# A change to a kernel

A Trainium2 kernel in raw Bass. Each change is traced through the code before it is run; then its result is given, and at the end why.

## The inputs

From the reference program:

~~~python
kernel_name = 'mk_decoder_postln_d1_seqx_r4_7557f7'
~~~

The reference program's inputs, by name, type and shape:

~~~text
x: float32 [16, 128, 1024]
ctx_4096: float32 [16, 128, 1024]
L0_attn_w_q: float32 [1024, 1024]
L0_attn_w_k: float32 [1024, 1024]
L0_attn_w_v: float32 [1024, 1024]
L0_attn_w_out: float32 [1024, 1024]
L0_xattn_weight: float32 [128, 128, 3]
L0_ffn_w_gate: float32 [2752, 1024]
L0_ffn_w_up: float32 [2752, 1024]
L0_ffn_w_down: float32 [1024, 2752]
~~~

## The kernel

This version passes the check below. Parts that the changes do not touch are left out, as marked.

~~~python
from contextlib import ExitStack
import numpy as np
import concourse.bass as bass
from concourse import mybir
P = 128
B, S, D = 16, 128, 1024
H, HD = 16, 64
KT = D // P
I = 2752
IT = -(-I // P)
HALF = 512
WCH = 16
CW = D * I // WCH // P
WPB = 8
PASS = 3 * WCH // WPB
PITCH = 1032
# ... lines 17 to 22 stand in the diff
F32 = mybir.dt.float32
BF16 = mybir.dt.bfloat16
F16 = mybir.dt.float16
# ... lines 26 to 28 left out
AX_X = mybir.AxisListType.X
RADD = bass.bass_isa.ReduceOp.add
RMAX = bass.bass_isa.ReduceOp.max
# ... lines 32 to 34 left out
def apart(eng):
    eng.nop(nofuse=True)
class Steps:
    def __init__(self, eng, sem):
        self.eng, self.sem, self.start, self.turn, self.n = eng, sem, 0, 0, 0
    def done(self, ins):
        ins.then_inc(self.sem, 1)
        self.n += 1
        return self.n
    def wait(self, n):
        self.eng.wait_ge(self.sem, self.start + self.turn + n)
    def loop(self, turn, per):
        self.start, self.turn, self.n, self.per = self.start + self.n, turn * per, 0, per
    def end_loop(self, turns, name):
        if self.n != self.per:
# ... lines 50 to 60 stand in the diff
            return stack.enter_context(nc.sbuf_tensor(name, shape, dt))
        def sem(name):
            return stack.enter_context(nc.semaphore(name))
        ps = stack.enter_context(nc.psum_tensor("ps", [P, 8, HALF], F32))
# ... lines 65 to 79 left out
        down8 = w8[:, 2 * KT * I:2 * KT * I + IT * D].rearrange("p (k n) -> p k n", k=IT)
        over_qkv = [(2 * KT * I + IT * D) // 4]
        over_out = [3 * KT * D]
# ... lines 83 to 96 stand in the diff
        silu = over(over_out, 2 * HALF).rearrange("p (a n) -> p a n", a=2)
        if over_qkv[0] > 3 * KT * D or over_out[0] > 4 * KT * D:
            raise ValueError("phase 2 buffers do not fit over the weights")
# ... lines 100 to 107 left out
        x_in = sb("x_in", [P, D], F32)
        parts = sb("parts", [P, 2, D], F16)
        xT = sb("xT", [P, 2, KT, P], F16)
        xfit = sb("xfit", [P, 8], F32)
        undo = sb("undo", [P, 3, 2], F32)
        rope_c = sb("rope_c", [P, HALF], F32)
        rope_s = sb("rope_s", [P, HALF], F32)
# ... lines 115 to 126 left out
        rstd = sb("rstd", [P, 2], F32)
        ctx9 = sb("ctx9", [P, 9, P], F32)
# ... lines 129 to 137 stand in the diff
        abs_part = sb("abs_part", [P, 3 * WCH], F32)
        abs_sum = sb("abs_sum", [P, 4], F32)
# ... lines 140 to 148 stand in the diff
        hscale = sb("hscale", [P, 4], F32)
        stats2 = sb("stats2", [P, 2, 6], F32)
# ... lines 151 to 164 left out
        parts_ready = sem("parts_ready")
# ... lines 166 to 174 left out
        sims_ready = sem("sims_ready")
        sims_stored = sem("sims_stored")
# ... lines 177 to 179 left out
        pj_free = [sem("pj_free0"), sem("pj_free1")]
        roped = sem("roped")
# ... lines 182 to 192 left out
        abs_done = sem("abs_done")
        abs_summed = sem("abs_summed")
# ... lines 195 to 209 stand in the diff
        hs_ready = sem("hs_ready")
        h_rounded = sem("h_rounded")
        hq_ready = sem("hq_ready")
        trh_full = [sem("trh_full0"), sem("trh_full1")]
        trh_free = [sem("trh_free0"), sem("trh_free1")]
# ... lines 215 to 226 left out
        def pj_out(b):
            return 4 * B - 1 if isinstance(b, int) and b == B - 1 else b * 4 + 6
        def o_parts(b):
            return 2 * B if isinstance(b, int) and b == B - 1 else b * 2 + 3
        PJ, TR, SC, OB = 0, 2, 4, 6
        TH, AC = 4, 6
# ... lines 233 to 249 left out
        def _(sp):
            for dst, src in ((idf[:], ident), (cosb[:], cos), (sinb[:], sin.rearrange("p (e i) -> p e i", e=2)),
                             (maskb[:], causal)):
                sp.dma_start(dst, src).then_inc(const_in, 16)
            sp.dma_start(x_in[:], x[0]).then_inc(x_loaded, 16)
            for m, w in enumerate((wqT, wkT, wvT, woT)):
# ... lines 256 to 258 left out
                        .then_inc(w_in[m][h], 16)
                if m == 1:
# ... lines 261 to 271 stand in the diff
                    idx = b * WPB + c if mode == "sum" else (b - PASS) * WPB + c
                    sp.dma_start(wch[:, c % 2], w_ffn[bass.ds(idx, 1)].rearrange("o p n -> p (o n)")) \
# ... lines 274 to 283 left out
                if has_next2:
                    sp.wait_ge(parts_ready, b * 2 + 2)
                    sp.dma_start(x_in[:], x[bass.ds(b + 2, 1)].rearrange("o s d -> s (o d)")).then_inc(x_loaded, 16)
                sp.wait_ge(ctx_squared, b)
                sp.wait_ge(ctx_mult, b)
                row = ctx[bass.ds(b, 1)].rearrange("o (p j) c -> p (o j) c", j=8)
# ... lines 290 to 297 left out
                if not has_next:
# ... lines 299 to 305 left out
                    for lo, hi in ((0, 7), (7, 14), (14, IT - 1)):
                        sp.dma_start(down8[:, lo:hi].bitcast(U8), src_t[:, lo:hi]).then_inc(ffn_in, 16)
                    sp.dma_start(down8[0:I - full, IT - 1].bitcast(U8), src[full:I]).then_inc(ffn_in, 16)
                if has_next and not has_next2:
# ... lines 310 to 318 stand in the diff
                            w_store(c - 2)
                        w_load(c)
                    if mode == "cut":
                        w_store(WPB - 2)
                        w_store(WPB - 1)
                if first:
# ... lines 325 to 344 stand in the diff
                sp.dma_start(out[bass.ds(i, 1)].rearrange("o s d -> s (o d)"), y[:]).then_inc(out_stored, 16)
            turn2(0, True)
            with sp.Fori(1, B - 2) as i:
                turn2(i, True)
            turn2(B - 2, False)
            turn2(B - 1, False)
            sp.wait_ge(out_stored, 16 * B)
        @block.tensor
        def _(pe):
            def transposes(pair, tiles, first_wait=None):
                for w in range(2):
                    pe.wait_ge(tr_free[w], pair)
                    for t in range(4):
                        ins = nc.tensor.transpose(ps[:, TR + w, t * P:(t + 1) * P], tiles[4 * w + t], idf[:])
                    ins.then_inc(tr_full[w], 1)
            def parts_T(pair, cut):
                pe.wait_ge(parts_ready, cut)
                for w in range(2):
                    pe.wait_ge(tr_free[w], pair)
                    bank = ps[:, TR + w].bitcast(F16)
                    for t in range(KT):
                        ins = nc.tensor.transpose(bank[:, t * P:(t + 1) * P], parts[:, w, t * P:(t + 1) * P], idh[:])
                    ins.then_inc(tr_full[w], 1)
            def product(bank, partsT, weights, half):
                for t in range(KT):
                    for a, w in ((0, 0), (0, 1), (1, 0)):
                        ins = nc.tensor.matmul(ps[:, bank], partsT[:, a, t], weights[:, t, w, half * HALF:(half + 1) * HALF],
                                               start=(t == 0 and a + w == 0), stop=(t == KT - 1 and a == 1))
                return ins
            def qkv(n, j):
                m, half = ((0, 0), (1, 0), (0, 1), (1, 1), (2, 0), (2, 1))[j]
                if j == 0:
                    for w in range(2):
# ... lines 378 to 403 stand in the diff
                if not (isinstance(uses, int) and uses == 0):
                    pe.wait_ge(pair_free[1], uses)
                bank = ps[:, 2].bitcast(BF16)
                for t in range(KT):
                    ins = nc.tensor.transpose(bank[:, t * P:(t + 1) * P], xq[:, t * P:(t + 1) * P], idb[:])
                ins.then_inc(pair_full[1], 1)
            def first_qkv(m):
                for half in range(2):
                    pe.wait_ge(tr_free[half], 1)
                    if m:
                        pe.wait_ge(pj_free[half], m)
                for t in range(KT):
                    pe.wait_ge(w_split, KT * m + t + 1)
                    for half in range(2):
                        for a, w in ((0, 0), (0, 1), (1, 0)):
                            ins = nc.tensor.matmul(ps[:, PJ + half], xT[:, a, t], w_parts[:, m, t, w, half * HALF:(half + 1) * HALF],
# ... lines 420 to 422 left out
            def turn(b, mode, has_next, has_next2):
# ... lines 424 to 429 left out
                def scores(u):
# ... lines 431 to 433 left out
                    for t in range(4):
                        for r in range(2):
                            ins = nc.tensor.matmul(ps[:, SC + r, t * P:(t + 1) * P], qkT[64 * r:64 * r + 64, 0, t],
                                                   qkT[64 * r:64 * r + 64, 1, t], start=True, stop=True)
                    ins.then_inc(scores_full, 1)
# ... lines 439 to 441 left out
                def pv(u):
                    for w in range(2):
                        pe.wait_ge(tr_free[w], tr_pair(b, 2 + u) + 1)
                    for c in range(2):
                        pe.wait_ge(pj_free[c], pj_uses(b, 4 + c) + 1)
                    pe.wait_ge(o_ready, b * 2 + u)
                    for r in range(2):
                        for t in range(4):
                            h = 2 * t + r
# ... lines 451 to 479 stand in the diff
                parts_T(tr_pair(b, 4), o_parts(b))
                proj(5)
                for w in range(2):
                    pe.wait_ge(tr_free[w], tr_pair(b, 4) + 1)
                if isinstance(b, int) and b == 0:
# ... lines 485 to 487 left out
                for c in range(2):
                    pe.wait_ge(pj_free[c], pj_out(b))
                    product(PJ + c, oT, w_parts[:, 3], c).then_inc(pj_full[c], 1)
# ... lines 491 to 500 left out
            def turn2(i, has_next):
                pe.wait_ge(pair_free[1], i * 4 + 1)
                for c, (at, n) in enumerate(CHUNKS):
                    w = c % 2
                    pe.wait_ge(pair_free[w], i * 4 + (1 + c // 2))
                    apart(pe)
                    for a, w8m in enumerate((gate8, up8)):
                        for t in range(KT):
# ... lines 509 to 519 stand in the diff
                    w = u % 2
                    if not (isinstance(i, int) and i == 0 and u < 2):
                        pe.wait_ge(trh_free[w], i * 2 + u // 2)
                    pe.wait_ge(hq_ready, i * 4 + HQ_NEEDS[u])
                    bank = ps[:, TH + w].bitcast(BF16)
                    for t in range(lo, hi):
                        ins = nc.tensor.transpose(bank[:, (t - lo) * P:(t - lo + 1) * P], hq[:, t * P:(t + 1) * P], idb[:])
                    ins.then_inc(trh_full[w], 1)
                if not (isinstance(i, int) and i == 0):
                    pe.wait_ge(acc_free, i)
                for t in range(IT):
                    if t in (0, 12):
                        for w in range(2):
                            pe.wait_ge(trh_free[w], i * 2 + (1 if t == 0 else 2))
# ... lines 534 to 548 left out
        def _(act):
# ... lines 550 to 555 left out
            def high_x(n, cuts):
                act.wait_ge(x_scale, n + 1)
                act.wait_ge(tr_full[1], cuts)
                nc.scalar.mul(parts[:, 0], x_in[:], xfit[:, 4:5]).then_inc(parts_high, 1)
            def v_chunk(n, c):
                act.wait_ge(pj_full[c], pj_uses(n, 4 + c) + 1)
                act.wait_ge(pv_full, n * 2)
                nc.scalar.mul(v[:, c * HALF:(c + 1) * HALF], ps[:, PJ + c], FOLD).then_inc(pj_free[c], 1)
            def round_x(n):
                act.wait_ge(xs_ready, n + 1)
                nc.scalar.activation(xrnd, x2n, ACT.Identity, scale=xscale[:, 0:1], bias=magic[:, 0:1]) \
                    .then_inc(x_rounded, 1)
            def high_w(n):
                m, t = n // KT, n % KT
                act.wait_ge(w_scale, m + 1)
# ... lines 571 to 576 stand in the diff
                        high_w(3 * KT + t)
                def abs_chunk(c):
                    if mode == "sum":
                        act.wait_ge(wch_loaded[c % 2], b * (16 * WPB // 2) + 16 * (c // 2 + 1))
                        nc.scalar.activation(wch[:, c % 2], wch[:, c % 2], ACT.Abs,
                                             accum_out=abs_part[:, bass.ds(b * WPB + c, 1)]).then_inc(wch_free[c % 2], 1)
                def exps(u):
                    for r in range(2):
                        act.wait_ge(max_ready, b * 4 + (2 * u + r + 1))
                        for t in range(4):
                            h = 8 * u + 2 * t + r
                            ins = nc.scalar.activation(prob[:, r, t], prob[:, r, t], ACT.Exp, scale=undo[:, 0, 0:1],
# ... lines 589 to 619 stand in the diff
                    act.wait_ge(w_split, 4 * KT)
# ... lines 621 to 623 left out
                if has_next:
# ... lines 625 to 643 left out
            for n in range(4 * KT):
# ... lines 645 to 650 left out
                if n == 3 * KT + 1:
                    v_chunk(0, 0)
                    v_chunk(0, 1)
                    low_out(1, xT[:, 1])
            turns(act, turn)
            def turn2(i, has_next):
                for c, (at, n) in enumerate(CHUNKS):
                    w = c % 2
# ... lines 659 to 664 stand in the diff
                                         scale=hscale[:, 0:1], bias=magic[:, 0:1]).then_inc(h_rounded, 1)
                if has_next:
                    round_x(i + 1)
            turn2(0, True)
            with act.Fori(1, B - 1) as i:
# ... lines 670 to 672 left out
        def _(dve):
            st = Steps(dve, dve_steps)
            def copy_bank0(pair, dst):
                dve.wait_ge(tr_full[0], pair + 1)
                nc.vector.tensor_copy(dst, ps[:, TR].rearrange("p (t n) -> p t n", t=4)).then_inc(tr_free[0], 1)
# ... lines 678 to 694 left out
            def power(dst, src):
                return nc.vector.tensor_scalar(dst.bitcast(U32), src.bitcast(U32), 0x7F800000, None, ALU.bitwise_and)
# ... lines 697 to 731 left out
            def scale_steps(src):
                s = st.done(nc.vector.tensor_reduce(amax[:, 0:1], src, AX_X, ALU.max, apply_absolute_value=True))
                st.wait(s)
                s = st.done(nc.vector.tensor_scalar(amax[:, 1:2], amax[:, 0:1], EPS_Q, None, ALU.max))
                st.wait(s)
                st.done(nc.vector.tensor_scalar(amax[:, 3:4], amax[:, 1:2], 1.0 / 127.0, None, ALU.mult))
                s = st.done(nc.vector.reciprocal(amax[:, 2:3], amax[:, 1:2]))
                st.wait(s)
            def norm_sums(buf):
                for c in range(2):
                    s = st.done(nc.vector.bn_stats(stats2[:, c], buf[:, c * HALF:(c + 1) * HALF]))
                st.wait(s)
                apart(dve)
                s = st.done(nc.vector.bn_aggr(mv2[:], stats2[:].rearrange("p a b -> p (a b)")))
                st.wait(s)
                nc.vector.tensor_scalar(rstd2[:, 0:1], mv2[:, 1:2], EPS_LN, None, ALU.add).then_inc(var2_ready, 1)
# ... lines 748 to 764 stand in the diff
                st.wait(st.done(norm_out(x2n, norms)))
                scale_steps(x2n)
                nc.vector.tensor_scalar(xscale[:, 0:1], amax[:, 2:3], 127.0, None, ALU.mult)
                nc.vector.tensor_scalar(xscale[:, 1:3], wsc[:, 0:2], amax[:, 3:4], None, ALU.mult).then_inc(xs_ready, 1)
            def integers_x(n):
                dve.wait_ge(x_rounded, n + 1)
                nc.vector.tensor_scalar(xq, xrnd, MAGIC, 127.0, ALU.subtract, ALU.min).then_inc(xq_ready, 1)
# ... lines 772 to 775 left out
            def split_w(m, tiles):
                for t in tiles:
                    n = KT * m + t
                    high, low = w_parts[:, m, t, 0], w_parts[:, m, t, 1]
# ... lines 780 to 787 left out
            def turn(b, mode, has_next, has_next2):
# ... lines 789 to 808 left out
                def mask_max(u):
                    dve.wait_ge(scores_full, b * 2 + (u + 1))
                    dve.wait_ge(tr_full[1], b * 6 if u == 0 else tr_pair(b, 2) + 1)
                    for r in range(2):
                        n = b * 4 + (2 * u + r + 1)
                        nc.vector.tensor_tensor(prob[:, r], ps[:, SC + r].rearrange("p (t n) -> p t n", t=4),
                                                maskb[:].unsqueeze(1).broadcast_to([P, 4, P]), ALU.min).then_inc(scores_free, 1)
                        dve.wait_ge(scores_free, n)
                        s = st.done(nc.vector.tensor_reduce(negmax[:, r], prob[:, r], AX_X, ALU.max))
                        st.wait(s)
                        nc.vector.tensor_scalar(negmax[:, r], negmax[:, r], undo[:, 0, 0:1], -1.0, ALU.mult, ALU.mult) \
                            .then_inc(max_ready, 1)
                def normalise(u):
                    dve.wait_ge(pv_full, b * 2 + (u + 1))
                    s = st.done(nc.vector.reciprocal(rinv[:, 8 * u:8 * u + 8], rowsum[:, 8 * u:8 * u + 8]))
                    st.wait(s)
                    if u == 0:
                        dve.wait_ge(tr_full[1], b * 6 + 1)
                    nc.vector.tensor_tensor(o[:, u * HALF:(u + 1) * HALF].rearrange("p (h d) -> p h d", d=HD),
# ... lines 828 to 871 stand in the diff
                cut_chunk(2)
                if has_next:
                    rope(b + 1, 3)
                normalise(1)
                split_wo(7)
# ... lines 877 to 892 stand in the diff
                    x_undo(2)
# ... lines 894 to 896 left out
                for c in range(2):
                    if c == 1 and not has_next:
                        xqT_out(0)
                    dve.wait_ge(pj_full[c], pj_out(b) + 1)
                    half = xres[:, c * HALF:(c + 1) * HALF]
                    nc.vector.scalar_tensor_tensor(out=half, in0=ps[:, PJ + c], scalar=undo[:, 0, 1:2], in1=half,
                                                   op0=ALU.mult, op1=ALU.add).then_inc(pj_free[c], 1)
                    dve.wait_ge(pj_free[c], pj_out(b) + 1)
# ... lines 905 to 978 left out
            st.wait(st.done(nc.vector.tensor_tensor(undo[:, 0, 1:2], xfit[:, 7:8], wboth[:, 1:2], ALU.mult)))
            turns(dve, turn, st, thresholds, DVE_TURN)
            def turn2(i, has_next):
                def h_max(c):
                    at, n = CHUNKS[c]
                    dve.wait_ge(pair_free[c % 2], i * 4 + (2 + c // 2))
                    return st.done(nc.vector.tensor_reduce(hmax[:, c:c + 1], hbuf[:, at:at + n], AX_X, ALU.max,
                                                           apply_absolute_value=True))
                for c, (at, n) in enumerate(CHUNKS):
                    w = c % 2
                    dve.wait_ge(silu_ready, i * len(CHUNKS) + (c + 1))
                    nc.vector.scalar_tensor_tensor(out=hbuf[:, at:at + n], in0=ps[:, 2 * w + 1, 0:n], scalar=xscale[:, 2:3],
# ... lines 991 to 996 stand in the diff
                st.wait(s)
                scale_steps(hmax[:, 0:len(CHUNKS)])
                nc.vector.tensor_scalar(hscale[:, 0:1], amax[:, 2:3], 127.0, None, ALU.mult).then_inc(hs_ready, 1)
                dve.wait_ge(hs_ready, i + 1)
                nc.vector.tensor_scalar(hscale[:, 1:2], amax[:, 3:4], wsc[:, 2:3], None, ALU.mult)
                for a in (1, 3):
                    s = st.done(nc.vector.tensor_scalar(hquarter(a), hquarter(a), hscale[:, 0:1], MAGIC, ALU.mult, ALU.add))
                for a in range(4):
                    if a % 2 == 0:
                        dve.wait_ge(h_rounded, i * 2 + (a // 2 + 1))
                    elif a == 1:
                        st.wait(s)
# ... lines 1009 to 1037 left out
        def _(pool):
            st = Steps(pool, pool_steps)
            def rope_add(n, j):
                pool.wait_ge(pj_free[j % 2], pj_uses(n, j) + 1)
                if isinstance(n, int) and n == 0:
                    dst = (q, k)[j // 2][:, j % 2 * HALF:(j % 2 + 1) * HALF]
                else:
                    dst = (q, k)[j % 2][:, j // 2 * HALF:(j // 2 + 1) * HALF]
                    pool.wait_ge(tr_full[j % 2], tr_pair(n - 1, j // 2) + 1)
                nc.gpsimd.tensor_tensor(dst, rope_c[:], rope_s[:], ALU.add).then_inc(roped, 1)
# ... lines 1048 to 1059 left out
            def rstd_out(n):
                pool.wait_ge(var2_ready, n)
                nc.gpsimd.tensor_tensor(rstd2[:, 1:2], rstd2[:, 0:1], expo[:, 0, 0:1], ALU.pow).then_inc(rstd2_ready, 1)
            def copy_x2(n):
                pool.wait_ge(xs_ready, n + 1)
                apart(pool)
                nc.gpsimd.tensor_copy(x2c[:], x2n).then_inc(x2_copied, 1)
            def turn(b, mode, has_next, has_next2):
# ... lines 1068 to 1070 left out
                else:
                    for w in range(2):
                        pool.wait_ge(pj_full[w], pj_uses(B - 1, 5) + 1)
                    pool.wait_ge(rstd_ready, b)
                    st.wait(st.done(nc.gpsimd.memset(down8[64:P, IT - 1], 0.0)))
                    nc.gpsimd.memset(x1p[:, 0:1], 0.0).then_inc(set_up2, 1)
                    nc.gpsimd.memset(x1p[:, D + 1:D + 2], 0.0).then_inc(set_up2, 1)
                pool.wait_ge(ctx_loaded, b * 32 + 32)
                pool.wait_ge(norms_ready, b + 1)
# ... lines 1080 to 1093 stand in the diff
                s = st.done(nc.gpsimd.tensor_tensor(inv[:, 0:9], floor[:, 0:9], expo[:, 0], ALU.pow))
                st.wait(s)
# ... lines 1096 to 1116 stand in the diff
                pool.wait_ge(abs_done, 1)
                nc.gpsimd.partition_all_reduce(abs_all[:, 0:3], abs_sum[:, 0:3], P, RADD).then_inc(abs_summed, 1)
# ... lines 1119 to 1130 left out
            pool.wait_ge(pj_full[1], pj_out(B - 1) + 1)
# ... lines 1132 to 1139 left out
def kernel(x, ctx_4096, L0_attn_w_q, L0_attn_w_k, L0_attn_w_v, L0_attn_w_out, L0_xattn_weight, L0_ffn_w_gate,
           L0_ffn_w_up, L0_ffn_w_down):
    import concourse.bacc as bacc
    from concourse.bass_utils import run_bass_kernel_spmd
    inv_freq = (np.float32(1.0) / np.float32(10000.0) ** (np.arange(0, HD, 2, dtype=np.float32) / np.float32(HD)))
# ... lines 1145 to 1154 stand in the diff
        "wqT": np.ascontiguousarray(np.asarray(L0_attn_w_q).T),
        "wkT": np.ascontiguousarray(np.asarray(L0_attn_w_k).T),
        "wvT": np.ascontiguousarray(np.asarray(L0_attn_w_v).T),
        "woT": np.ascontiguousarray(np.asarray(L0_attn_w_out).T),
        "w_ffn": np.concatenate([np.ascontiguousarray(np.asarray(w).T).reshape(WCH, P, CW)
                                 for w in (L0_ffn_w_gate, L0_ffn_w_up, L0_ffn_w_down)]),
        "conv_w": np.ascontiguousarray(np.asarray(L0_xattn_weight).transpose(1, 2, 0)),
        "cos": np.repeat(np.cos(angle).astype(np.float32), 2, axis=-1),
# ... lines 1163 to 1169 stand in the diff
    out = nc.dram_tensor("out", (B, S, D), F32, kind="ExternalOutput").ap()
    decoder(nc, *given, out)
    return run_bass_kernel_spmd(nc, [arrays], core_ids=[0]).results[0]["out"]
~~~

## The check

Each version is built for the chip and then run in the instruction-level simulator with its race detector on. The run must end, and the outputs must be finite and agree with the reference within bounds. A version can fail by a data race, a semaphore race, a deadlock, NaN or inf, wrong values, a read of memory that it has not written, or a refusal by the build. The simulator fills memory that was never written with NaN and refuses most reads of bytes that still belong to an earlier tile. The race detector takes semaphore waits and drains, with what follows from them, as order. Queue order serves between TensorE's matmuls and transposes, except in the row-tile case below; on another engine it does not order a compute instruction's write after an earlier compute instruction's read, whatever the distance. It also counts as data races, when nothing orders them, two engines on one PSUM bank and 32-partition quadrant, reads included; two matmuls from different row tiles of one tiling mode into one bank and quadrant; and two Pool instructions in which different Q7 cores both read or both write the same 16 partitions, the cores being counted from each operand's start partition. A wait on an engine's compute instruction covers its earlier compute instructions. Most reads of SBUF or PSUM bytes last written under another tensor's name are refused, padding included.

## Change 1, to the kernel above

~~~diff
--- before.py
+++ after.py
@@ -17,6 +17,7 @@
 MAGIC = 12582912.0
 FIT = 2.0 ** 14
 FOLD = 2.0 ** -21
+GROW = 2.0 ** 10
 EPS_LN, EPS_Q, EPS_COS = 1e-5, 1e-5, 1e-8
 ALU = mybir.AluOpType
 ACT = mybir.ActivationFunctionType
@@ -50,11 +51,11 @@
             raise ValueError(f"{name}: {self.n} steps in a turn, {self.per} said")
         self.start, self.turn, self.n = self.start + turns * self.per, 0, 0
 DVE_TURN = {"sum": 17, "cut": 27, "plain": 17}
-POOL_TURN = {"sum": 10, "cut": 10, "plain": 10}
+POOL_TURN = {"sum": 5, "cut": 5, "plain": 5}
 DVE_TURN2 = 23
-def decoder(nc, x, ctx, wqT, wkT, wvT, woT, w_ffn, conv_w, cos, sin, causal, ident, select, out):
+def decoder(nc, x, ctx, wqT, wkT, wvT, woT, w_ffn, conv_w, cos, sin, causal, ident, out):
     x1_dram = nc.dram_tensor("x1_scratch", (B, S, D), F32, kind="Internal").ap()
-    sim_dram = nc.dram_tensor("sim_scratch", (B, 3, 3, PITCH), BF16, kind="Internal").ap()
+    sim_dram = nc.dram_tensor("sim_scratch", (B, 3, PITCH), F32, kind="Internal").ap()
     tern_dram = nc.dram_tensor("ternary_scratch", (3 * WCH, P, CW), U8, kind="Internal").ap()
     with ExitStack() as stack:
         def sb(name, shape, dt):
@@ -83,14 +84,12 @@
         def over(area, words):
             area[0] += words
             return weights[:].rearrange("p j n -> p (j n)")[:, area[0] - words:area[0]]
-        prodG = over(over_qkv, 3 * D).rearrange("p (k n) -> p k n", k=3)
+        convG = over(over_qkv, 4 * D).rearrange("p (j n) -> p j n", j=4)
+        conv_parts = convG[:, 0:3].rearrange("p j n -> p (j n)").bitcast(F16).rearrange("p (k a n) -> p k a n", k=3, a=2)
         x1p = over(over_qkv, D + 2)
         x2n = over(over_qkv, D)
-        xrnd = over(over_qkv, D)
-        xq = over(over_qkv, D // 2).bitcast(BF16)
         xqT = over(over_qkv, D // 2).bitcast(BF16).rearrange("p (t n) -> p t n", n=P)
-        convw = over(over_qkv, 3 * P).rearrange("p (k n) -> p k n", k=3)
-        selb = over(over_qkv, 3 * P // 2)[0:9].bitcast(BF16).rearrange("p (k n) -> p k n", k=3)
+        convw_parts = over(over_qkv, 3 * P).bitcast(F16).rearrange("p (a k n) -> p a k n", a=2, k=3)
         hbuf = over(over_out, I)
         hq = over(over_out, IT * P // 2).bitcast(BF16)
         hT = over(over_out, IT * P // 2).bitcast(BF16).rearrange("p (t n) -> p t n", n=P)
@@ -129,9 +128,9 @@
         sq = sb("sq", [P, 9, P], F32)
         nsq = sb("nsq", [P, 9], F32)
         dot = sb("dot", [P, 8], F32)
-        simw = sb("simw", [P, 8, 16], F32)
-        simp = sb("simp", [P, 3, 2, 8], BF16)
-        zrow = sb("zrow", [P, 4], BF16)
+        simw = sb("simw", [P, 3, 16], F32)
+        cosines = sb("cosines", [P, 2, 8], F32)
+        zrow = sb("zrow", [P, 1], F32)
         wch = sb("wch", [P, 2, CW], F32)
         below = sb("below", [P, CW], FP8)
         tern = sb("tern", [P, 2, CW], FP8)
@@ -140,9 +139,12 @@
         abs_all = sb("abs_all", [P, 4], F32)
         thr_all = sb("thr_all", [P, PASS], F32)
         thr = sb("thr", [P, 2], F32)
-        sims = wch[0:9, 0, 0:D // 2].bitcast(BF16)
-        self32 = wch[0:9, 1, 0:3 * P].rearrange("p (k n) -> p k n", k=3)
+        sims = [wch[:, 0, 0:D], wch[:, 1, 0:D], x_in[:]]
+        convw = rope_s[:, 0:3 * P]
+        xq = rope_c[:].bitcast(BF16)
+        xrnd = xT[:].rearrange("p a t n -> p (a t n)").bitcast(F32)
         x2c, y = q, k
+        cfit = sb("cfit", [P, 5], F32)
         hmax = sb("hmax", [P, 8], F32)
         amax = sb("amax", [P, 4], F32)
         xscale = sb("xscale", [P, 4], F32)
@@ -195,15 +197,19 @@
         tern_stored = [sem("tern_stored0"), sem("tern_stored1")]
         dve_steps, pool_steps = sem("dve_steps"), sem("pool_steps")
         ffn_in = sem("ffn_in")
-        const2_in = sem("const2_in")
+        convw_in = sem("convw_in")
         set_up2 = sem("set_up2")
         padded = sem("padded")
         x1_loaded = sem("x1_loaded")
         sims_loaded = sem("sims_loaded")
         pair_full = [sem("pair_full0"), sem("pair_full1")]
         pair_free = [sem("pair_free0"), sem("pair_free1")]
-        spread_full = sem("spread_full")
+        conv_max = sem("conv_max")
+        conv_max_all = sem("conv_max_all")
+        convw_ready = sem("convw_ready")
         weighed = sem("weighed")
+        conv_high = sem("conv_high")
+        conv_ready = sem("conv_ready")
         acc_full = sem("acc_full")
         acc_free = sem("acc_free")
         silu_ready = sem("silu_ready")
@@ -261,11 +267,15 @@
                     sp.wait_ge(parts_ready, 1)
                     sp.dma_start(x_in[:], x[1]).then_inc(x_loaded, 16)
             sp.wait_ge(set_up, 3)
-            for part in range(3):
-                sp.dma_start(sim_dram[:, part, 0, 0:1], zrow[0:B, 0:1], allow_slow_non_contiguous=True).then_inc(sims_stored, 16)
+            sp.dma_start(sim_dram[:, 0, 0:1], zrow[0:B], allow_slow_non_contiguous=True).then_inc(sims_stored, 16)
+            def load_sims(n):
+                for kk in range(3):
+                    for row in range(3):
+                        lo, hi = (-(-max(P * r - kk, 0) // 3) for r in (row, row + 1))
+                        sp.dma_start(sims[kk][lo:hi], sim_dram[bass.ds(n, 1), row, 0:D].broadcast_to([hi - lo, D])) \
+                            .then_inc(sims_loaded, 16)
             def load_x1(n):
                 sp.dma_start(x1p[:, 1:D + 1], x1_dram[bass.ds(n, 1)].rearrange("o s d -> s (o d)")).then_inc(x1_loaded, 16)
-                sp.dma_start(sims, sim_dram[bass.ds(n, 1), :, :, 0:D].rearrange("o q r t -> (o q r) t")).then_inc(sims_loaded, 16)
             def turn(b, mode, has_next, has_next2):
                 def w_load(c):
                     sp.wait_ge(wch_free[c % 2], b * (WPB // 2) + c // 2)
@@ -310,9 +320,11 @@
                     for w in range(2):
                         sp.wait_ge(pj_full[w], pj_uses(B - 1, 5) + 1)
                         sp.wait_ge(tern_stored[w], 16 * PASS * WPB // 2)
-                    sp.dma_start(self32, select.rearrange("r (k c) -> r k c", k=3)).then_inc(const2_in, 16)
-                    sp.dma_start(convw, conv_w).then_inc(const2_in, 16)
                     load_x1(0)
+                    sp.wait_ge(parts_ready, 2 * B - 2)
+                    load_sims(0)
+                    sp.wait_ge(roped, 4 * B)
+                    sp.dma_start(convw, conv_w).then_inc(convw_in, 16)
                 if mode != "plain":
                     for c in range(2, WPB):
                         if mode == "cut":
@@ -325,20 +337,24 @@
                     sp.wait_ge(w_split, 4 * KT)
                     residual_load()
                 if not has_next:
+                    sp.wait_ge(weighed, 3)
+                    load_sims(1)
                     sp.wait_ge(pair_free[0], 1)
                     load_x1(1)
                 sp.wait_ge(sims_ready, b + 1)
                 for j, row in ((0, 1), (1, 2), (1, 0)):
                     off = 1 if row == 0 else 0
-                    dst = sim_dram[bass.ds(b, 1), :, row, off:off + D].rearrange("o q (p t) -> p (o q) t", t=8)
-                    sp.dma_start(dst, simp[:, :, j]).then_inc(sims_stored, 16)
+                    dst = sim_dram[bass.ds(b, 1), row, off:off + D].rearrange("o (p t) -> p (o t)", t=8)
+                    sp.dma_start(dst, cosines[:, j]).then_inc(sims_stored, 16)
                 sp.wait_ge(x1_ready, b + 1)
                 sp.dma_start(x1_dram[bass.ds(b, 1)].rearrange("o s d -> s (o d)"), xres).then_inc(x1_stored, 16)
             turns(sp, turn)
             sp.wait_ge(x1_stored, 16 * B)
-            sp.wait_ge(sims_stored, 16 * 3 * (B + 1))
+            sp.wait_ge(sims_stored, 16 * (3 * B + 1))
             def turn2(i, load):
                 if load:
+                    sp.wait_ge(weighed, i * 3 + 6)
+                    load_sims(i + 2)
                     sp.wait_ge(pair_free[0], i * 4 + 5)
                     load_x1(i + 2)
                 sp.wait_ge(out_ready, i + 1)
@@ -378,26 +394,15 @@
                         pe.wait_ge(tr_free[w], n * 6 - 4)
                 pe.wait_ge(pj_free[j % 2], pj_uses(n, j))
                 product(PJ + j % 2, xT, w_parts[:, m], half).then_inc(pj_full[j % 2], 1)
-            def spread(n, kk, bank=TH):
-                if kk == 0:
-                    pe.wait_ge(sims_loaded, n * 16 + 16)
-                    if not (isinstance(n, int) and n < 2):
-                        for w in range(2):
-                            pe.wait_ge(trh_free[w], n * 2 - 2)
-                if not (isinstance(n, int) and n == 0 and kk == 0):
-                    pe.wait_ge(weighed, n * 3 + kk)
-                for c in range(2):
-                    ins = nc.tensor.matmul(ps[:, bank + c], selb[:, kk], sims[:, c * HALF:(c + 1) * HALF],
-                                           start=True, stop=True)
-                ins.then_inc(spread_full, 1)
             def conv(n, uses):
                 if not (isinstance(uses, int) and uses == 0):
                     pe.wait_ge(pair_free[0], uses)
                 for kk in range(3):
-                    pe.wait_ge(weighed, n * 3 + (kk + 1))
-                    for c in range(2):
-                        ins = nc.tensor.matmul(ps[:, c], convw[:, kk], prodG[:, kk, c * HALF:(c + 1) * HALF],
-                                               start=(kk == 0), stop=(kk == 2))
+                    pe.wait_ge(conv_ready, n * 3 + (kk + 1))
+                    for a, w in ((0, 0), (0, 1), (1, 0)):
+                        for c in range(2):
+                            ins = nc.tensor.matmul(ps[:, c], convw_parts[:, w, kk], conv_parts[:, kk, a, c * HALF:(c + 1) * HALF],
+                                                   start=(kk == 0 and a + w == 0), stop=(kk == 2 and a == 1))
                 ins.then_inc(pair_full[0], 1)
             def xq_T(n, uses):
                 pe.wait_ge(xq_ready, n + 1)
@@ -451,29 +456,21 @@
                             ins = nc.tensor.matmul(ps[:, OB + u, h * HD:(h + 1) * HD], probT[:, r, t],
                                                    v[:, (8 * u + h) * HD:(8 * u + h + 1) * HD], start=True, stop=True)
                     ins.then_inc(pv_full, 1)
-                def spread0(kk):
-                    if not has_next:
-                        if kk == 0:
-                            pe.wait_ge(set_up2, 3)
-                            for c in range(2):
-                                pe.wait_ge(pj_free[c], pj_out(b))
-                        spread(0, kk, PJ)
                 qk_T(0)
                 proj(0)
-                spread0(0)
                 scores(0)
                 qk_T(1)
                 proj(1)
-                spread0(1)
                 prob_T(0)
-                spread0(2)
                 scores(1)
                 proj(2)
-                if not has_next:
-                    pe.wait_ge(weighed, 3)
-                    conv(0, 0)
                 pv(0)
                 prob_T(1)
+                if not has_next:
+                    pe.wait_ge(convw_ready, 1)
+                    for c in range(2):
+                        pe.wait_ge(pj_free[c], pj_out(b))
+                    conv(0, 0)
                 proj(3)
                 pv(1)
                 proj(4)
@@ -509,11 +506,8 @@
                             ins = nc.tensor.matmul(ps[:, 2 * w + a, 0:n], xqT[:, t], w8m[:, t, at:at + n],
                                                    start=(t == 0), stop=(t == KT - 1))
                     ins.then_inc(pair_full[w], 1)
-                    if has_next and 1 <= c <= 3:
-                        spread(i + 1, c - 1)
                 if has_next:
                     conv(i + 1, i * 4 + 4)
-                    pe.wait_ge(weighed, i * 3 + 6)
                 if isinstance(i, int) and i == 0:
                     pe.wait_ge(padded, 1)
                 for u, (lo, hi) in enumerate(HT_USES):
@@ -571,6 +565,11 @@
                 if n >= 2:
                     act.wait_ge(w_split, n - 1)
                 nc.scalar.mul(w_parts[:, m, t, 0], weights[:, n + 2], wnorm[:, m, 2:3]).then_inc(w_high, 1)
+            def conv_high_part(n, kk):
+                act.wait_ge(weighed, n * 3 + (kk + 1))
+                if not (isinstance(n, int) and n == 0 and kk == 0):
+                    act.wait_ge(conv_ready, n * 3 + kk)
+                nc.scalar.copy(conv_parts[:, kk, 0], convG[:, kk + 1]).then_inc(conv_high, 1)
             def turn(b, mode, has_next, has_next2):
                 def high_wo(t):
                     if isinstance(b, int) and b == 0:
@@ -589,31 +588,37 @@
                                                        bias=negmax[:, r, t:t + 1], accum_out=rowsum[:, h:h + 1])
                     ins.then_inc(prob_ready, 1)
                 copy_bank1(tr_pair(b, 0), qkT[:, 1])
+                if not has_next:
+                    conv_high_part(0, 0)
                 act.wait_ge(scores_full, b * 2 + 1)
                 copy_bank1(tr_pair(b, 1), qkT[:, 1])
                 exps(0)
+                if not has_next:
+                    conv_high_part(0, 1)
                 act.wait_ge(ctx_loaded, b * 32 + 32)
                 act.wait_ge(dots_ready, b)
                 nc.scalar.square(sq[:], ctx9[:]).then_inc(ctx_squared, 1)
                 high_wo(5)
                 abs_chunk(0)
+                abs_chunk(1)
                 act.wait_ge(pv_full, b * 2)
                 copy_bank1(tr_pair(b, 2), probT[:, 1])
+                if not has_next:
+                    conv_high_part(0, 2)
                 exps(1)
                 high_wo(6)
-                abs_chunk(1)
                 abs_chunk(2)
                 abs_chunk(3)
                 act.wait_ge(pv_full, b * 2 + 1)
                 copy_bank1(tr_pair(b, 3), probT[:, 1])
                 high_wo(7)
-                if not has_next:
-                    round_x(0)
                 abs_chunk(4)
                 abs_chunk(5)
                 act.wait_ge(o_ready, b * 2 + 2)
                 act.wait_ge(tr_full[1], b * 6 + 2 if not isinstance(b, int) else min(6 * b + 2, 6 * B - 5))
                 nc.scalar.copy(parts[:, 0], o[:]).then_inc(parts_high, 1)
+                if not has_next:
+                    round_x(0)
                 if has_next:
                     v_chunk(b + 1, 0)
                 if isinstance(b, int) and b == 0:
@@ -659,6 +664,8 @@
                     act.wait_ge(pair_full[w], i * 4 + (2 + c // 2))
                     nc.scalar.activation(silu[:, w, 0:n], ps[:, 2 * w, 0:n], ACT.Silu, scale=xscale[:, 1:2]) \
                         .then_inc(silu_ready, 1)
+                    if has_next and 2 <= c <= 4:
+                        conv_high_part(i + 1, c - 2)
                 act.wait_ge(hs_ready, i + 1)
                 for a in (0, 2):
                     nc.scalar.activation(hquarter(a), hquarter(a), ACT.Identity,
@@ -748,17 +755,35 @@
             def norm_out(buf, n):
                 dve.wait_ge(rstd2_ready, n)
                 return nc.vector.tensor_scalar(buf, buf, mv2[:, 0:1], rstd2[:, 1:2], ALU.subtract, ALU.mult)
-            def weigh(n, kk, bank=TH):
+            def convw_factors():
+                dve.wait_ge(conv_max_all, 1)
+                st.wait(st.done(nc.vector.tensor_scalar(cfit[:, 1:2], cfit[:, 1:2], 1e-30, None, ALU.max)))
+                st.wait(st.done(power(cfit[:, 2:3], cfit[:, 1:2])))
+                st.wait(st.done(nc.vector.reciprocal(cfit[:, 3:4], cfit[:, 2:3])))
+                st.done(nc.vector.tensor_scalar(cfit[:, 4:5], cfit[:, 2:3], 1.0 / FIT / GROW, None, ALU.mult))
+                st.wait(st.done(nc.vector.tensor_scalar(cfit[:, 3:4], cfit[:, 3:4], FIT, None, ALU.mult)))
+                high, low = (convw_parts[:, a].rearrange("p k n -> p (k n)") for a in range(2))
+                st.wait(st.done(nc.vector.tensor_scalar(high, convw, cfit[:, 3:4], None, ALU.mult)))
+                nc.vector.scalar_tensor_tensor(out=low, in0=convw, scalar=cfit[:, 3:4], in1=high, op0=ALU.mult,
+                                               op1=ALU.subtract).then_inc(convw_ready, 1)
+            def weigh(n, kk):
                 if kk == 0:
                     dve.wait_ge(x1_loaded, n * 16 + 16)
-                dve.wait_ge(spread_full, n * 3 + (kk + 1))
-                nc.vector.tensor_tensor(prodG[:, kk], ps[:, bank:bank + 2].rearrange("p a n -> p (a n)"),
-                                        x1p[:, kk:kk + D], ALU.mult).then_inc(weighed, 1)
+                    if not (isinstance(n, int) and n == 0):
+                        dve.wait_ge(conv_ready, n * 3)
+                dve.wait_ge(sims_loaded, n * 144 + 48 * (kk + 1))
+                nc.vector.scalar_tensor_tensor(out=convG[:, kk + 1], in0=x1p[:, kk:kk + D], scalar=GROW, in1=sims[kk],
+                                               op0=ALU.mult, op1=ALU.mult).then_inc(weighed, 1)
+            def conv_low_part(n, kk):
+                dve.wait_ge(conv_high, n * 3 + (kk + 1))
+                nc.vector.tensor_tensor(conv_parts[:, kk, 1], convG[:, kk + 1], conv_parts[:, kk, 0], ALU.subtract) \
+                    .then_inc(conv_ready, 1)
             def residual(n, uses):
                 dve.wait_ge(pair_full[0], uses + 1)
                 if not (isinstance(n, int) and n == 0):
                     dve.wait_ge(x2_copied, n)
-                nc.vector.tensor_tensor(x2n, ps[:, 0:2].rearrange("p a n -> p (a n)"), x1p[:, 1:D + 1], ALU.add) \
+                nc.vector.scalar_tensor_tensor(out=x2n, in0=ps[:, 0:2].rearrange("p a n -> p (a n)"), scalar=cfit[:, 4:5],
+                                               in1=x1p[:, 1:D + 1], op0=ALU.mult, op1=ALU.add) \
                     .then_inc(pair_free[0], 1)
                 dve.wait_ge(pair_free[0], uses + 1)
             def scale_x(norms):
@@ -828,44 +853,48 @@
                                             ps[:, OB + u].rearrange("p (h d) -> p h d", d=HD),
                                             rinv[:, 8 * u:8 * u + 8].unsqueeze(2).broadcast_to([P, 8, HD]), ALU.mult) \
                         .then_inc(o_ready, 1)
-                if not has_next:
-                    dve.wait_ge(const2_in, 32)
-                    nc.vector.tensor_copy(selb, self32).then_inc(set_up2, 1)
-                    dve.wait_ge(set_up2, 3)
+                last = not has_next
+                if last:
+                    dve.wait_ge(convw_in, 16)
+                    nc.vector.tensor_reduce(cfit[:, 0:1], convw, AX_X, ALU.max, apply_absolute_value=True).then_inc(conv_max, 1)
+                    dve.wait_ge(set_up2, 2)
                 copy_bank0(tr_pair(b, 0), qkT[:, 0])
                 if has_next:
                     rope(b + 1, 0)
-                else:
-                    weigh(0, 0, PJ)
+                if last:
+                    weigh(0, 0)
                 mask_max(0)
                 copy_bank0(tr_pair(b, 1), qkT[:, 0])
                 split_wo(2)
                 cut_chunk(0)
                 if has_next:
                     rope(b + 1, 1)
-                else:
-                    weigh(0, 1, PJ)
+                if last:
+                    weigh(0, 1)
+                    conv_low_part(0, 0)
+                    convw_factors()
                 split_wo(3)
                 dve.wait_ge(pv_full, b * 2)
                 copy_bank0(tr_pair(b, 2), probT[:, 0])
-                if not has_next:
-                    weigh(0, 2, PJ)
+                if last:
+                    weigh(0, 2)
+                    conv_low_part(0, 1)
                 mask_max(1)
+                if last:
+                    conv_low_part(0, 2)
                 dve.wait_ge(ctx_squared, b + 1)
                 dve.wait_ge(sims_ready, b)
                 nc.vector.reduce_sum(nsq[:], sq[:], AX_X).then_inc(norms_ready, 1)
                 split_wo(4)
                 cut_chunk(1)
-                if not has_next:
-                    residual(0, 0)
-                    norm_sums(x2n)
                 normalise(0)
                 copy_bank0(tr_pair(b, 3), probT[:, 0])
                 split_wo(5)
                 if has_next:
                     rope(b + 1, 2)
-                else:
-                    scale_x(1)
+                if last:
+                    residual(0, 0)
+                    norm_sums(x2n)
                 if has_next2:
                     x_maximum(b + 2)
                 split_wo(6)
@@ -877,16 +906,18 @@
                 cut_chunk(3)
                 dve.wait_ge(parts_high, o_parts(b))
                 nc.vector.tensor_tensor(parts[:, 1], o[:], parts[:, 0], ALU.subtract).then_inc(parts_ready, 1)
+                if last:
+                    scale_x(1)
                 dve.wait_ge(ctx_mult, b + 1)
                 nc.vector.reduce_sum(dot[:], sq[:, 0:8], AX_X).then_inc(dots_ready, 1)
                 if has_next2:
                     x_factors(b + 2)
-                if not has_next:
-                    integers_x(0)
                 dve.wait_ge(pj_full[1], b * 4 + 3)
                 if isinstance(b, int) and b == 0:
                     dve.wait_ge(w_split, 4 * KT)
                 high_out(tr_pair(b, 4), oT[:, 0])
+                if last:
+                    integers_x(0)
                 cut_chunk(4)
                 if has_next2:
                     low_x(b + 2, b * 2 + 4)
@@ -991,6 +1022,8 @@
                                                    in1=silu[:, w, 0:n], op0=ALU.mult, op1=ALU.mult).then_inc(pair_free[w], 1)
                     if c:
                         h_max(c - 1)
+                    if has_next and 2 <= c <= 4:
+                        conv_low_part(i + 1, c - 2)
                     if has_next and 1 <= c <= 3:
                         weigh(i + 1, c - 1)
                 s = h_max(len(CHUNKS) - 1)
@@ -1080,14 +1113,15 @@
                 nc.gpsimd.tensor_tensor(sq[:, 0:8], ctx9[:, 0:8], ctx9[:, 1:9], ALU.mult).then_inc(ctx_mult, 1)
                 if has_next2:
                     x_all(b + 2)
+                if has_next:
+                    rope_add(b + 1, 2)
+                if has_next:
+                    rope_add(b + 1, 3)
                 if not has_next:
-                    rstd_out(1)
-                if has_next:
-                    rope_add(b + 1, 2)
-                if has_next:
-                    rope_add(b + 1, 3)
+                    pool.wait_ge(conv_max, 1)
+                    nc.gpsimd.partition_all_reduce(cfit[:, 1:2], cfit[:, 0:1], P, RMAX).then_inc(conv_max_all, 1)
                 pool.wait_ge(dots_ready, b + 1)
-                floor, inv, part, self_, rest = (simw[:, s] for s in range(5))
+                floor, inv, part = (simw[:, s] for s in range(3))
                 apart(pool)
                 s = st.done(nc.gpsimd.tensor_scalar(floor[:, 0:9], nsq[:], EPS_COS ** 2, None, ALU.max))
                 st.wait(s)
@@ -1096,21 +1130,10 @@
                 s = st.done(nc.gpsimd.tensor_tensor(part[:, 0:8], nsq[:, 0:8], inv[:, 0:8], ALU.mult))
                 s = st.done(nc.gpsimd.tensor_tensor(part[:, 8:16], dot[:], inv[:, 0:8], ALU.mult))
                 st.wait(s)
-                s = st.done(nc.gpsimd.tensor_tensor(self_[:, 0:8], part[:, 0:8], inv[:, 0:8], ALU.mult))
-                s = st.done(nc.gpsimd.tensor_tensor(self_[:, 8:16], part[:, 8:16], inv[:, 1:9], ALU.mult))
-                st.wait(s)
-                pool.wait_ge(sims_stored, b * 48 + 48)
-                left = self_
-                for a in range(3):
-                    flat = simp[:, a].rearrange("p a b -> p (a b)")
-                    apart(pool)
-                    ins = nc.gpsimd.tensor_copy(flat, left)
-                    if a == 2:
-                        ins.then_inc(sims_ready, 1)
-                        break
-                    st.wait(st.done(ins))
-                    st.wait(st.done(nc.gpsimd.tensor_tensor(rest, left, flat, ALU.subtract)))
-                    left, rest = rest, part
+                pool.wait_ge(sims_stored, b * 48 + 16)
+                apart(pool)
+                st.wait(st.done(nc.gpsimd.tensor_tensor(cosines[:, 0], part[:, 0:8], inv[:, 0:8], ALU.mult)))
+                nc.gpsimd.tensor_tensor(cosines[:, 1], part[:, 8:16], inv[:, 1:9], ALU.mult).then_inc(sims_ready, 1)
                 pool.wait_ge(var_ready, b + 1)
                 nc.gpsimd.tensor_tensor(rstd[:, 1:2], rstd[:, 0:1], expo[:, 0, 0:1], ALU.pow).then_inc(rstd_ready, 1)
             def abs_total():
@@ -1145,10 +1168,6 @@
     angle = np.arange(S, dtype=np.float32)[:, None] * inv_freq.astype(np.float32)[None, :]
     sine = np.sin(angle).astype(np.float32)
     row = np.arange(P)
-    select = np.zeros((9, 3, P), np.float32)
-    for shift in range(3):
-        for c in range(P):
-            select[(3 * c + shift) // P::3, shift, c] = 1.0
     arrays = {
         "x": np.asarray(x),
         "ctx": np.ascontiguousarray(np.asarray(ctx_4096).transpose(0, 2, 1)),
@@ -1163,7 +1182,6 @@
         "sin": np.concatenate([-sine, sine], axis=-1),
         "causal": np.where(row[:, None] >= row[None, :], np.float32(3e38), np.float32(-3e38)).astype(np.float32),
         "ident": np.eye(P, dtype=np.float32),
-        "select": select.reshape(9, 3 * P),
     }
     nc = bacc.Bacc("TRN2", target_bir_lowering=False, num_devices=1)
     given = [nc.dram_tensor(name, a.shape, mybir.dt.from_np(a.dtype), kind="ExternalInput").ap() for name, a in arrays.items()]
~~~

### Trace

1. Hunks in order.
- GROW is added, and POOL_TURN goes 10 to 5. `select` is dropped, and sim_dram becomes F32 [B, 3, PITCH].
- convG (4*D words) replaces prodG over the weights, with conv_parts as an F16 view of convG[:, 0:3]. convw_parts replaces convw and selb.
- simw shrinks, simp becomes cosines (F32), and zrow is F32 [P, 1].
- sims become views of wch[0], wch[1] and x_in. convw lies over rope_s, xq over rope_c and xrnd over xT. cfit is new.
- Semaphores: convw_in, conv_max, conv_max_all, convw_ready, conv_high and conv_ready come in; const2_in and spread_full go.
- SP: load_sims issues nine broadcast DMAs. Stores become three per turn, and load_sims(1) and load_sims(i+2) wait on weighed.
- PE: spread is removed. conv does three F16 products per tap, and conv(0,0) moves after prob_T(1).
- ACT: conv_high_part is added, and round_x(0) and abs_chunk(1) move.
- DVE: convw_factors, conv_low_part and a new weigh are added. residual(0,0), scale_x and integers_x move later.
- Pool: a partition_all_reduce of cfit replaces rstd_out(1) at that place, and cosines are written directly.
- Host: select is removed.

2. Layout of convG. conv_parts[:, kk] has 2*D F16, which is D words, exactly convG[:, kk]. weigh writes convG[:, kk+1]. High part kk writes the first half of convG[:, kk], which held the product of tap kk-1. Does it overwrite that product too early? `act.wait_ge(conv_ready, n * 3 + kk)` requires low part kk-1 to be done, and that was its last reader. For kk=0 the target is convG[0], which no product uses. The aliasing is sound within one n.

3. Aliasing across n. weigh(1,0) writes convG[1], which conv(0) reads as conv_parts[1]. DVE has passed `dve.wait_ge(pair_full[0], uses + 1)` in residual(0) before it, and that increment sits on conv's last matmul. ACT's high part for n=1 follows its wait on pair_full[0] at c=2, a later PE instruction. Both are ordered.

4. Step counts. Pool counted steps are floor, inv, two parts and cosines[0], which makes 5, equal to POOL_TURN. cosines[1] carries sims_ready and is not counted. The wait `sims_stored, b * 48 + 16` at b=0 asks for the zrow store (16), and at b=15 for 16 + 15*48 = 736. SP issues the next stores only after sims_ready, so every wait asks for the full total then issued.

5. Reuse of x_in, wch and rope_s. `parts_ready, 2 * B - 2` is the count of the last low_x: b=B-3 gives (B-3)*2+4 = 2B-2, so x_in has been cut. tern_stored covers wch, and `roped, 4 * B` covers rope_s. The sim_dram rows for n=0 were stored long before, and Pool's sims_stored wait chains into sims_ready, which SP waits on. These addresses are written by the loads before weigh reads them.

6. sims_loaded. load_sims(0) issues nine DMAs with no wait between them, all incrementing one semaphore. weigh(0,0) waits for 48, weigh(0,1) for 96 and weigh(0,2) for 144. Can 48 be met by parts of later DMAs? The Trainium skill's DMA page says that a DMA's semaphore counts its engines separately, that completion is not FIFO per issuing engine, and that DMAs in flight on one semaphore can satisfy a wait before the earlier one has landed. For kk=0 the ranges are 0..43, 43..86 and 86..128. A 43-partition DMA uses k=1, so 15 of its 16 arrive at once. No printed line closes this. The 48 and 96 waits are a semaphore hazard; 144 is a full total. Whether the simulator's DMA completions expose it is not settled by the printed lines.

7. Magnitudes. convw is scaled by FIT over a power of two, so it stays below 2^15 in F16. The products carry 2^10, so an overflow would need a weighted x1 near 64. residual multiplies by power/FIT/GROW, which undoes both. The scaling is consistent.

8. New cross-engine cycle in the last turn, b = B-1 = 15. The DVE order as printed is:
- conv_max increment
- `dve.wait_ge(set_up2, 2)`
- copy_bank0
- weigh(0,0)
- mask_max(0)
- weigh(0,1)
- conv_low_part(0,0)
- convw_factors()
- later mask_max(1)
- `reduce_sum(nsq[:], sq[:], AX_X).then_inc(norms_ready, 1)`

convw_factors starts with `dve.wait_ge(conv_max_all, 1)`. Who increments that? Only Pool's `partition_all_reduce(cfit[:, 1:2], cfit[:, 0:1], P, RMAX).then_inc(conv_max_all, 1)`.

9. Pool's order in the same turn. set_up2 memsets, `pool.wait_ge(ctx_loaded, b * 32 + 32)`, `pool.wait_ge(norms_ready, b + 1)`, the ctx_mult product over sq, then `pool.wait_ge(conv_max, 1)` and the reduce. At b=15 the norms_ready wait asks for 16. DVE's printed reduce_sum gives one increment per turn, so 15 stand after turns 0 to 14. The sixteenth comes from the reduce_sum that follows convw_factors in DVE's queue.

10. Could another increment supply the sixteenth? The Pool product after the wait overwrites sq[:, 0:8], which this turn's reduce_sum must have read, so b + 1 has to mean this turn's sum. No other printed line increments norms_ready. Is the Pool reduce perhaps reached earlier in the queue? The hunk places it after both rope_add lines, and these follow ctx_mult, which follows the wait. So DVE waits for Pool's reduce, and Pool waits for DVE's reduce_sum. Each is later in its own queue than the other's wait.

11. Comparison with the removed block. In the old order Pool's rstd_out(1) stood in this place and waited for var2_ready, raised by norm_sums after DVE's norms_ready increment. That chain ran forwards; the new one runs backwards. The stall holds on every schedule: PE then stops at `pe.wait_ge(convw_ready, 1)` at the latest, and no output of phase 2 is stored.

12. Remaining places. Pool's reduce reads and writes cfit in SBUF, which is legal for that engine. conv writes banks 0 and 1 after pj_free reaches pj_out(B-1) = 63. The moved round_x(0) and integers_x(0) stand behind the stall.

13. Weighing. Two faults remain: the shared sims_loaded semaphore, possible as a semaphore race and met shortly before in the same turn, and the DVE–Pool cycle over conv_max_all and norms_ready, certain on every schedule. The certain one ranks first. The forecast is a hang in the last turn of the first phase, with a semaphore race as the alternative.

Verdict before the run: it deadlocks (chance of passing: 4 in 100).

### Result

The version failed with a semaphore race.

~~~text
SemaphoreRace: DVE (I-6089) waits for semaphore $172 sims_loaded >= 48, which can be met by SP (I-516) (incremented it to 16), SP (I-517) (incremented it to 32), SP (I-518) (incremented it to 48) and also by SP (I-522) (incremented it to 112), SP (I-523) (incremented it to 128), SP (I-524) (incremented it to 144): on hardware the wait may pass after either.
~~~

## Trying a fix

Step 6 found it: `sims_loaded >= 48`, met by I-516 to I-518 or I-522 to I-524; each tap needs its own semaphore. Step 8's cycle needs the Pool reduce before `norms_ready`. Besides, `scale_x(1)` needs the dropped `rstd_out(1)`, restored before Pool's `dots_ready` wait.

~~~diff
--- before.py
+++ after.py
@@ -202,5 +202,5 @@
         padded = sem("padded")
         x1_loaded = sem("x1_loaded")
-        sims_loaded = sem("sims_loaded")
+        sims_loaded = [sem("sims_loaded0"), sem("sims_loaded1"), sem("sims_loaded2")]
         pair_full = [sem("pair_full0"), sem("pair_full1")]
         pair_free = [sem("pair_free0"), sem("pair_free1")]
@@ -274,5 +274,5 @@
                         lo, hi = (-(-max(P * r - kk, 0) // 3) for r in (row, row + 1))
                         sp.dma_start(sims[kk][lo:hi], sim_dram[bass.ds(n, 1), row, 0:D].broadcast_to([hi - lo, D])) \
-                            .then_inc(sims_loaded, 16)
+                            .then_inc(sims_loaded[kk], 16)
             def load_x1(n):
                 sp.dma_start(x1p[:, 1:D + 1], x1_dram[bass.ds(n, 1)].rearrange("o s d -> s (o d)")).then_inc(x1_loaded, 16)
@@ -772,5 +772,5 @@
                     if not (isinstance(n, int) and n == 0):
                         dve.wait_ge(conv_ready, n * 3)
-                dve.wait_ge(sims_loaded, n * 144 + 48 * (kk + 1))
+                dve.wait_ge(sims_loaded[kk], n * 48 + 48)
                 nc.vector.scalar_tensor_tensor(out=convG[:, kk + 1], in0=x1p[:, kk:kk + D], scalar=GROW, in1=sims[kk],
                                                op0=ALU.mult, op1=ALU.mult).then_inc(weighed, 1)
@@ -1109,4 +1109,6 @@
                     nc.gpsimd.memset(x1p[:, 0:1], 0.0).then_inc(set_up2, 1)
                     nc.gpsimd.memset(x1p[:, D + 1:D + 2], 0.0).then_inc(set_up2, 1)
+                    pool.wait_ge(conv_max, 1)
+                    nc.gpsimd.partition_all_reduce(cfit[:, 1:2], cfit[:, 0:1], P, RMAX).then_inc(conv_max_all, 1)
                 pool.wait_ge(ctx_loaded, b * 32 + 32)
                 pool.wait_ge(norms_ready, b + 1)
@@ -1119,6 +1121,5 @@
                     rope_add(b + 1, 3)
                 if not has_next:
-                    pool.wait_ge(conv_max, 1)
-                    nc.gpsimd.partition_all_reduce(cfit[:, 1:2], cfit[:, 0:1], P, RMAX).then_inc(conv_max_all, 1)
+                    rstd_out(1)
                 pool.wait_ge(dots_ready, b + 1)
                 floor, inv, part = (simw[:, s] for s in range(3))
~~~

Each tap's wait now asks for the full total of its three loads, and the next set is issued only after `weighed`. Pool's reduce needs only `conv_max`, and `rstd_out(1)` follows `ctx_mult`, so both chains run forwards. Two more semaphores should fit. The risk is in places never reached before: the later uses of the buffers laid over rope_c, rope_s, xT and wch, and unseen Pool lines. A pass is somewhat more likely than not. Chance of passing: 66 in 100.

The patched version passed the check.

The run confirms the patched version as a whole, in the simulator and not on a chip. The race is cured with no wait beyond the tap's own loads. Moving the reduce holds Pool's `ctx_mult` product of the last turn behind `conv_max`. Besides `conv_max`, the moved reduce stands behind Pool's waits on `pj_full` and `rstd_ready`. The try is too strict in saying that each tap needs its own semaphore and that the cycle needs the reduce before `norms_ready`. By the printed code, a wait for the full `n * 144 + 144` before tap 0 would also be ordered, and `convw_factors()` behind DVE's `norms_ready` increment would also break the cycle; neither was run. That `rstd_out(1)` was needed rests on left-out Pool lines; no run tested either Pool move alone.

## Why change 1 failed

A wait for part of what several unordered DMAs add to one semaphore does not tell whose increments met it. That follows from the message and the Trainium skill's DMA page. Before the change one DMA per n filled `sims`, and PE awaited its full total, `n * 16 + 16`. On a chip `weigh` could multiply by stale bytes of `wch`; not run on one. For the hang: a wait must not stand ahead of what its setter waits for.

The trace in hindsight. Step 13 went wrong. Step 6 had the exact fault, with 48 and 96 as partial totals, but left open whether completions in the simulator expose it, and step 13 called it only "possible". The last sentence of step 5, that the loads write these addresses before `weigh` reads them, was false for taps 0 and 1. The race detector needs order, not a bad schedule, and no order was printed, so the wait was certain to be flagged. It also stands earlier in DVE's queue than `convw_factors()`, as step 13 itself noted.

Steps 8 to 10 hold by the printed code. That hang was not reported, since the run stopped first; no run showed it. The patched version lacks the cycle, as its reduce stands ahead of Pool's `norms_ready` wait.

Step 11 passed over a further gap: with `rstd_out(1)` dropped, no printed line of the failing version serves `dve.wait_ge(rstd2_ready, n)` for n = 1 in `scale_x(1)`. A left-out Pool line might, though likely none does, since the kernel before the change raised that count in the turn. Step 6's k = 1 for 43 partitions rests on the page's divisor rule and was not needed. Step 1 says that the stores become three per turn; they were three per turn before as well, and only the `zrow` stores went from three to one. Step 4's count of five leaves out the `memset` of `down8` that Pool also counts through `st.done` in the last turn; the patched version keeps it, so it did no harm.

When several DMAs share one semaphore, a wait that counts only some of their increments, and that is not already met by increments the engine knows landed, is a semaphore race on every schedule, unless the others are ordered after the wait or after the increments it counts; rank it by where the wait stands in its queue, ahead of a hang further on.
